# Reworked opening of the attention front and rebalanced tail of the FFN with its residual add

A Trainium2 kernel in raw Bass, reviewed for correctness before it was run.

## The reference

~~~python
import numpy as np
import jax
import jax.numpy as jnp
def _softmax(x, axis=-1):
    return jax.nn.softmax(x, axis=axis)
def _gelu(x):
    return jax.nn.gelu(x, approximate=True)
def _silu(x):
    return jax.nn.silu(x)
def _sigmoid(x):
    return jax.nn.sigmoid(x)
def _layernorm(x, axis=-1, eps=1e-05):
    m = jnp.mean(x, axis=axis, keepdims=True)
    v = jnp.var(x, axis=axis, keepdims=True)
    return (x - m) / jnp.sqrt(v + eps)
def _scatter_add(tgt, idx, src, axis=0):
    return tgt.at[idx].add(src)
def _segment_sum(src, seg, n):
    return jax.ops.segment_sum(src, seg, n)
kernel_name = 'mk_sandwich_d1_jaxref_r2_a9e720'
def setup_inputs(seed: int=0):
    np.random.seed(seed)
    _w = jnp.asarray
    def _L0_attn_setup():
        import jax, jax.numpy as jnp
        import numpy as np
        H = 16
        W = 128
        NEG = -1000000000.0
        key = jax.random.key(seed)
        k1, k2 = jax.random.split(key)
        x = jax.random.normal(k1, (4, 2048, 512), dtype=jnp.float32)
        w_qkv = jax.random.normal(k2, (512, 1536), dtype=jnp.float32) * 0.02
        return {'x': x, 'w_qkv': w_qkv}
    _L0_attn_in = _L0_attn_setup()
    def _L0_ffn_setup():
        import jax, jax.numpy as jnp
        import numpy as np
        B, S, H, F, E = (8, 1024, 512, 2048, 8)
        INIT_LAMBDA = 0.2
        key = jax.random.key(seed)
        ks = jax.random.split(key, 12)
        std = 0.02
        return {'hidden_states': jax.random.normal(ks[0], (B, S, H), jnp.float32), 'gate_w1': jax.random.normal(ks[1], (H, H), jnp.float32) * 0.01, 'gate_b1': jnp.zeros((H,), jnp.float32), 'gate_w2': jax.random.normal(ks[2], (E, H), jnp.float32) * 0.01, 'gate_b2': jnp.full((E,), INIT_LAMBDA, jnp.float32), 'W1': jax.random.normal(ks[3], (F, H), jnp.float32) * std, 'b1': jax.random.normal(ks[4], (F,), jnp.float32) * std, 'W2': jax.random.normal(ks[5], (H, F), jnp.float32) * std, 'b2': jax.random.normal(ks[6], (H,), jnp.float32) * std, 'TW1': jax.random.normal(ks[7], (E, F, H), jnp.float32) * std, 'Tb1': jax.random.normal(ks[8], (E, F), jnp.float32) * std, 'TW2': jax.random.normal(ks[9], (E, H, F), jnp.float32) * std, 'Tb2': jax.random.normal(ks[10], (E, H), jnp.float32) * std}
    _L0_ffn_in = _L0_ffn_setup()
    _d = {'L0_attn_x': _L0_attn_in['x'], 'L0_attn_w_qkv': _L0_attn_in['w_qkv'], 'L0_ffn_gate_w1': _L0_ffn_in['gate_w1'], 'L0_ffn_gate_b1': _L0_ffn_in['gate_b1'], 'L0_ffn_gate_w2': _L0_ffn_in['gate_w2'], 'L0_ffn_gate_b2': _L0_ffn_in['gate_b2'], 'L0_ffn_W1': _L0_ffn_in['W1'], 'L0_ffn_b1': _L0_ffn_in['b1'], 'L0_ffn_W2': _L0_ffn_in['W2'], 'L0_ffn_b2': _L0_ffn_in['b2'], 'L0_ffn_TW1': _L0_ffn_in['TW1'], 'L0_ffn_Tb1': _L0_ffn_in['Tb1'], 'L0_ffn_TW2': _L0_ffn_in['TW2'], 'L0_ffn_Tb2': _L0_ffn_in['Tb2']}
    _x0 = _d['L0_attn_x']
    _d['L0_attn_x'] = jax.random.normal(jax.random.fold_in(jax.random.key(seed), 1), (4, 2048, 512), dtype=_x0.dtype)
    del _x0
    return _d
def reference(L0_attn_x, L0_attn_w_qkv, L0_ffn_gate_w1, L0_ffn_gate_b1, L0_ffn_gate_w2, L0_ffn_gate_b2, L0_ffn_W1, L0_ffn_b1, L0_ffn_W2, L0_ffn_b2, L0_ffn_TW1, L0_ffn_Tb1, L0_ffn_TW2, L0_ffn_Tb2):
    def _L0_attn_ref(x, w_qkv):
        import jax, jax.numpy as jnp
        import numpy as np
        H = 16
        W = 128
        NEG = -1000000000.0
        B, L, D = x.shape
        E = D // H
        nw = L // W
        qkv = x @ w_qkv
        q, k, v = jnp.split(qkv, 3, axis=-1)
        def to_win(t):
            return t.reshape(B, L, H, E).transpose(0, 2, 1, 3).reshape(B, H, nw, W, E)
        q, k, v = map(to_win, (q, k, v))
        pad = lambda t: jnp.pad(t, ((0, 0), (0, 0), (1, 1), (0, 0), (0, 0)))
        kp, vp = (pad(k), pad(v))
        k_ctx = jnp.concatenate([kp[:, :, i:i + nw] for i in range(3)], axis=3)
        v_ctx = jnp.concatenate([vp[:, :, i:i + nw] for i in range(3)], axis=3)
        scale = E ** (-0.5)
        scores = jnp.einsum('bhnqe,bhnke->bhnqk', q * scale, k_ctx)
        key_pos = (jnp.arange(nw)[:, None] - 1) * W + jnp.arange(3 * W)[None, :]
        valid = (key_pos >= 0) & (key_pos < L)
        scores = jnp.where(valid[None, None, :, None, :], scores, NEG)
        attn = jax.nn.softmax(scores, axis=-1)
        out = jnp.einsum('bhnqk,bhnke->bhnqe', attn, v_ctx)
        return out.reshape(B, H, L, E).transpose(0, 2, 1, 3).reshape(B, L, D)
    def _L0_ffn_ref(hidden_states, gate_w1, gate_b1, gate_w2, gate_b2, W1, b1, W2, b2, TW1, Tb1, TW2, Tb2):
        import jax, jax.numpy as jnp
        import numpy as np
        B, S, H, F, E = (8, 1024, 512, 2048, 8)
        INIT_LAMBDA = 0.2
        x = hidden_states
        h = jax.nn.relu(jnp.einsum('bsh,oh->bso', x, gate_w1) + gate_b1)
        g = jnp.einsum('bso,eo->bse', h, gate_w2) + gate_b2
        g = g.mean(axis=1)
        mW1 = W1 + jnp.einsum('be,efh->bfh', g, TW1)
        mb1 = b1 + g @ Tb1
        mW2 = W2 + jnp.einsum('be,ehf->bhf', g, TW2)
        mb2 = b2 + g @ Tb2
        u = jax.nn.gelu(jnp.einsum('bsh,bfh->bsf', x, mW1) + mb1[:, None, :])
        out = jnp.einsum('bsf,bhf->bsh', u, mW2) + mb2[:, None, :]
        return out
    x = L0_attn_x
    x = x + _layernorm(_L0_attn_ref(_layernorm(x, axis=-1), L0_attn_w_qkv), axis=-1)
    x = x + _layernorm(_L0_ffn_ref(_layernorm(x, axis=-1), L0_ffn_gate_w1, L0_ffn_gate_b1, L0_ffn_gate_w2, L0_ffn_gate_b2, L0_ffn_W1, L0_ffn_b1, L0_ffn_W2, L0_ffn_b2, L0_ffn_TW1, L0_ffn_Tb1, L0_ffn_TW2, L0_ffn_Tb2), axis=-1)
    return x
_drawn_inputs = setup_inputs
def setup_inputs(seed=0):
    import zlib
    import numpy as np
    out = dict(_drawn_inputs(seed))
    spreads = {'L0_ffn_gate_b1': (0.0, 0.737), 'L0_ffn_gate_b2': (0.20000000298023224, 0.2)}
    factors = {'L0_ffn_gate_w1': 3.548, 'L0_ffn_Tb1': 4.153, 'L0_ffn_Tb2': 2.72}
    for name, (base, spread) in spreads.items():
        noise = np.random.default_rng([zlib.crc32(name.encode()), seed]).standard_normal(out[name].shape)
        drawn = base * np.exp(spread * noise) if base else spread * noise
        out[name] = jnp.asarray(drawn.astype(out[name].dtype))
    for name, factor in factors.items():
        out[name] = (out[name] * factor).astype(out[name].dtype)
    return out
~~~

## The kernel before

This version passed the check below.

Parts that the change does not touch are left out, as marked.

~~~python
from contextlib import ExitStack
import concourse.bass as bass
from concourse import mybir
ALU = mybir.AluOpType
ACT = mybir.ActivationFunctionType
AX_X = mybir.AxisListType.X
F32 = mybir.dt.float32
F32R = mybir.dt.float32r
P = 128
D = 512
HEADS = 16
E = D // HEADS
WIN = 128
BATCH, SEQ = 4, 2048
TOKENS = BATCH * SEQ
CH = 512
TILES = CH // P
CHUNKS = TOKENS // CH
EPS = 1e-5
QH = 4
QUADS = HEADS // QH
SCALE = float(E) ** -0.5
FF = 2048
EXPERTS = 8
RING = 9
W_RING = 4
# ... lines 27 to 34 left out
def attention_programs(nc, ident, eps, power, unused, x, w_qkv, qk_dram, v_dram, o_dram):
    KD = D // P
    PAIRS = CHUNKS // 2
    QKG = 2 * D // P
    GROUPS = QKG + TILES
    BANKS = 4
    SLOTS = 4
    W = SEQ // WIN
    ROUNDS = QUADS * BATCH
    HALF = W // 2
    STEPS = ROUNDS * HALF
    STACK = 3 * E
    AHEAD, LAG = 3, 2
    PROBS = 8
    TRIO = 3
    UNITS = 2 * QH
    FRONT = AHEAD * UNITS // GROUPS
    PIECES = (0, P, D, 2 * D, 3 * D)
    with ExitStack() as ctx:
        def sb(name, shape, dt, stack=ctx):
            return stack.enter_context(nc.sbuf_tensor("a_" + name, shape, dt))
        def psum(name, shape, stack=ctx):
            return stack.enter_context(nc.psum_tensor("a_" + name, shape, F32))
        def sem(name):
            return nc.alloc_semaphore("a_" + name)
# ... lines 60 to 79 left out
            rstd = sb("rstd", [P, TILES], F32, front_mem)
            std = sb("std", [P, TILES], F32, front_mem)
            moments = sb("moments", [P, TILES, 2], F32, front_mem)
            stats = sb("stats", [P, TILES, 6], F32, front_mem)
            turn = [psum(f"turn{i}", [P, CH], front_mem) for i in range(2)]
            acc = [psum(f"acc{i}", [P, CH], front_mem) for i in range(BANKS)]
        probs = sb("probs", [P, PROBS, QH, 3 * WIN], F32)
        v_sb = sb("v_sb", [P, W, QH * E], F32)
        total = sb("total", [P, 2, 2, QH, WIN], F32)
        out_t = sb("out_t", [P, 2, 3, WIN], F32)
        out = sb("out", [P, 2, 2, QH * E], F32)
        gate_front = dict(
            w_in=sb("gate_w_in", [P, KD, D], F32),
# ... lines 93 to 104 left out
        ps_out = psum("ps_out", [P, 3, WIN])
        w_loaded = [sem(f"w_loaded{i}") for i in range(len(PIECES) - 1)]
        w_hi_done = sem("w_hi_done")
        w_lo_done = sem("w_lo_done")
        front_const = sem("front_const")
        x_loaded = [sem(f"x_loaded{i}") for i in range(2)]
        stats_chain = sem("stats_chain")
        stats_seen = sem("stats_seen")
        stats_done = sem("stats_done")
        std_done = sem("std_done")
        rstd_done = sem("rstd_done")
        xn_done = sem("xn_done")
        turned = sem("turned")
# ... lines 118 to 143 left out
        out_stored = [sem(f"out_stored{i}") for i in range(2)]
        def rows(c):
            return bass.ds(c * CH, CH)
        def span(w):
# ... lines 148 to 163 left out
        def sync(sp, along):
            def load_x(i, p):
                src = x[rows(2 * i + p), :].rearrange("(t p) d -> p t d", p=P)
                sp.dma_start(x_in[:, p], src).then_inc(x_loaded[p], 16)
            def store_qk(i, p, g):
                c = 2 * i + p
# ... lines 170 to 179 left out
            def chunk(i, p, more=True):
                c = 2 * i + p
                if more:
                    sp.wait_ge(xn_done, c + 1)
                    load_x(i + 1, p)
                for g in range(QKG):
# ... lines 186 to 190 left out
            def store(g):
                sp.wait_ge(norm_done, g + 1)
                quad, at = divmod(2 * WIN * g, TOKENS)
                dst = o_dram[at:at + 2 * WIN, quad * QH * E:(quad + 1) * QH * E].rearrange("(w p) e -> p w e", p=P)
                sp.dma_start(dst, out[:, g % 2]).then_inc(out_stored[g % 2], 16)
            def row(g):
                sp.wait_ge(rows_done, g + 1)
                w = 2 * (g % HALF)
                for i in range(2):
                    sp.dma_start(q_st[STACK:STACK + 1, :, (w + i) * WIN:(w + i + 1) * WIN].bitcast(F32),
                                 max_rows[QH * i:QH * (i + 1), g % 2, :].bitcast(F32)).then_inc(rows_landed[g % 2], 16)
            load_x(0, 0)
            for i in range(len(PIECES) - 1):
                cols = slice(PIECES[i], PIECES[i + 1])
                if i == 1:
                    sp.wait_ge(x_loaded[0], 16)
                sp.dma_start(w_in[:, :, cols], w_qkv[:, cols].rearrange("(k p) n -> p k n", p=P)).then_inc(w_loaded[i], 16)
            load_x(0, 1)
# ... lines 209 to 218 left out
            for T in range(STEPS + LAG):
                if T == 2:
                    for s in range(SLOTS):
                        sp.wait_ge(qk_stored[s], 16 * (1 + CHUNKS * QKG // SLOTS))
                    for p in range(2):
                        sp.wait_ge(v_stored[p], 16 * QUADS * (1 + PAIRS))
                n, c = divmod((T - 2) // 2, 4)
                if T >= 2 and T % 2 == 0 and n + 1 < ROUNDS:
# ... lines 227 to 238 left out
                if T == 0:
                    sp.wait_ge(v_done, TILES * (CHUNKS + 1))
                    for p in range(2):
                        sp.wait_ge(v_stored[p], 16 * QUADS * 3)
                    for c in range(4):
                        load_v(0, c)
# ... lines 245 to 247 left out
        def gpsimd(pool, along):
            pool.memset(ident[:, :], 0.0).then_inc(front_const, 1)
            pool.memset(eps[:, :], EPS).then_inc(front_const, 1)
            pool.memset(power[:, :], -0.5).then_inc(front_const, 1)
# ... lines 252 to 262 left out
                pool.wait_ge(const_done, 2 + i)
            pool.memset(pick[:, :], 0.0).then_inc(const_done, 1)
            pool.wait_ge(const_done, 4)
            pool.affine_select(out=pick[:, :], in_=pick[:, :], compare_op=ALU.not_equal, fill=1.0,
                               base=0, pattern=[[-1, 2], [-E, QH]], channel_multiplier=1).then_inc(const_done, 1)
            pool.wait_ge(const_done, 5)
            pool.memset(k_st[STACK:STACK + 1, :, :].bitcast(F32), 1.0).then_inc(const_done, 1)
            def parts(m):
                w = m % W
                lo, hi = span(w)
                return [probs[:, (m - w + kb) % PROBS, :, (w - span(kb)[0]) * WIN:(w - span(kb)[0] + 1) * WIN]
                        for kb in range(lo, hi)]
            def first_two(g, i):
# ... lines 276 to 281 left out
                add = pool.tensor_tensor(total[:, g % 2, i], p[0], p[1], ALU.add)
                add.then_inc(part_summed if len(p) > 2 else summed, 1)
            def third(g, i):
                m = 2 * g + i
                lo, hi = span(m % W)
                p = parts(m)
                if len(p) > 2:
                    pool.wait_ge(exp_done, QH * (m - m % W + hi))
                    pool.wait_ge(part_summed, threes(m))
                    pool.tensor_tensor(total[:, g % 2, i], total[:, g % 2, i], p[2], ALU.add).then_inc(summed, 1)
            for g in range(STEPS):
                along(g)
# ... lines 294 to 301 left out
        def scalar(act, along):
            act.sem_inc(v_done, TILES)
            act.wait_ge(front_const, 4)
            def take_sqrt(n):
                act.wait_ge(stats_done, n)
                act.activation(std[:, :], moments[:, :, 1], ACT.Sqrt, bias=eps[:, :]).then_inc(std_done, 1)
            def xt_block(c, p, k):
                act.wait_ge(turned, KD * (c + 1) + k + 1)
                act.activation(xt_hi[:, p, k, :], turn[k % 2][:, :], ACT.Copy).then_inc(xt_hi_done, 1)
            def qk_group(i, p, g):
                c = 2 * i + p
                act.wait_ge(qk_stored[g % SLOTS], 16 * (2 * c + g // SLOTS + 1))
                act.wait_ge(acc_done, GROUPS * c + g + 1)
                act.activation(qk[:, g % SLOTS, 0, :], acc[g % BANKS][:, :], ACT.Copy).then_inc(qk_hi_done, 1)
            def v_tile(i, p, t):
                c = 2 * i + p
                act.wait_ge(v_stored[p], 16 * QUADS * (i + 1))
                act.wait_ge(acc_done, GROUPS * c + QKG + t + 1)
                act.activation(v[:, p, t, :], acc[(QKG + t) % BANKS][:, :],
                               ACT.Copy).then_inc(v_done, 1)
            def chunk(i, p, last=False, prefetch=False):
                c = 2 * i + p
                if not last:
# ... lines 325 to 333 left out
            def split_weights(i):
                cols = slice(PIECES[i], PIECES[i + 1])
                act.wait_ge(w_loaded[i], 16)
                act.activation(w_hi[:, :, cols], w_in[:, :, cols], ACT.Copy).then_inc(w_hi_done, 1)
            act.activation(unused[:, :], eps[:, :], ACT.Sqrt)
            take_sqrt(1)
            split_weights(0)
            for k in range(KD):
                xt_block(0, 0, k)
            for i in range(1, len(PIECES) - 1):
                split_weights(i)
            with act.Fori(0, PAIRS - 1) as i:
                chunk(i, 0)
                chunk(i, 1)
            for s in range(SLOTS):
                act.wait_ge(qk_stored[s], 16 * (1 + (SEQ // CH) * QKG // SLOTS))
            chunk(PAIRS - 1, 0, prefetch=True)
            act.activation(unused[:, :], eps[:, :], ACT.Exp)
            chunk(PAIRS - 1, 1, last=True)
            def weights(g, x):
# ... lines 354 to 360 left out
                act.activation(probs[:, m % PROBS, h, 0:(hi - lo) * WIN], ps_keys[x % TRIO][:, 0:(hi - lo) * WIN],
                               ACT.Exp, scale=SCALE).then_inc(exp_done, 1)
            def copy_out(g):
                act.wait_ge(pv_done, g + 1)
                if g >= 2:
                    act.wait_ge(out_turned, g - 1)
                act.activation(out_t[:, g % 2].rearrange("p w q -> p (w q)"),
                               ps_out[:, :, :].rearrange("p w q -> p (w q)"), ACT.Copy).then_inc(out_copied, 1)
            for T in range(STEPS + LAG):
                for x in range(3):
# ... lines 371 to 378 left out
        def vector(dve, along):
# ... lines 380 to 395 left out
            def xt_block(c, p, k):
                dve.wait_ge(xt_hi_done, KD * c + k + 1)
                dve.tensor_tensor(xt_lo[:, p, k, :], turn[k % 2][:, :], xt_hi[:, p, k, :],
                                  ALU.subtract).then_inc(xt_lo_done, 1)
            def qk_group(c, g):
                dve.wait_ge(qk_hi_done, QKG * c + g + 1)
                dve.tensor_tensor(qk[:, g % SLOTS, 1, :], acc[g % BANKS][:, :], qk[:, g % SLOTS, 0, :],
                                  ALU.subtract).then_inc(qk_lo_done, 1)
            def chunk(i, p):
                c = 2 * i + p
# ... lines 406 to 421 left out
            def copy_rows(g):
# ... lines 423 to 425 left out
                dve.tensor_copy(max_rows[:, g % 2, :], ps_turn[0:2 * QH, 0, :]).then_inc(rows_done, 1)
            def normalise(g):
                dve.wait_ge(out_turned, g + 1)
                dve.reciprocal(inv_sum[:, g % 2, :], ps_turn[:, 3, 0:2 * QH]).then_inc(inv_done, 1)
                dve.wait_ge(inv_done, g + 1)
                if g >= 2:
                    dve.wait_ge(out_stored[g % 2], 16 * (g // 2))
                dve.tensor_tensor(out[:, g % 2].rearrange("p w (h e) -> p (w h) e", h=QH),
                                  ps_turn[:, 1:3, :].rearrange("p w (h e) -> p (w h) e", h=QH),
                                  inv_sum[:, g % 2, :].unsqueeze(2).to_broadcast([P, 2 * QH, E]),
                                  ALU.mult).then_inc(norm_done, 1)
            take_stats(0, 0)
            normalise_x(0, 0)
            def split_weights(i):
                cols = slice(PIECES[i], PIECES[i + 1])
                dve.wait_ge(w_hi_done, i + 1)
                dve.tensor_tensor(w_lo[:, :, cols], w_in[:, :, cols], w_hi[:, :, cols], ALU.subtract).then_inc(w_lo_done, 1)
            split_weights(0)
            for k in range(KD):
                xt_block(0, 0, k)
            for i in range(1, len(PIECES) - 1):
                split_weights(i)
            with dve.Fori(0, PAIRS - 1) as i:
                chunk(i, 0)
                chunk(i, 1)
            chunk(PAIRS - 1, 0)
# ... lines 452 to 472 left out
        def tensor(pe, along):
            pe.sem_inc(turned, KD)
            pe.wait_ge(front_const, 4)
            def turn_block(c, p, k):
                pe.wait_ge(xn_done, c + 1)
                pe.wait_ge(xt_lo_done, KD * c + k + 1)
                for t in range(TILES):
                    mm = pe.transpose(turn[k % 2][:, t * P:(t + 1) * P], xn[:, t, k * P:(k + 1) * P], ident[:, :])
                mm.then_inc(turned, 1)
            def product(out, terms):
                for n, (lhs, rhs) in enumerate(terms):
# ... lines 484 to 552 left out
            def values(g):
# ... lines 554 to 563 left out
                for i in range(2):
# ... lines 565 to 567 left out
                    for kb in range(lo, hi):
                        col = (w - span(kb)[0]) * WIN
                        for h in range(QH):
                            pe.matmul(ps_out[h * E:(h + 1) * E, i, :], v_sb[:, kb, h * E:(h + 1) * E],
                                      probs[:, (m - w + kb) % PROBS, h, col:col + WIN],
                                      start=(kb == lo), stop=(kb == hi - 1), skip_group_check=True)
            def sums(g):
                for i in range(2):
                    pe.wait_ge(summed, 2 * g + i + 1)
                    for h in range(QH):
                        mm = pe.matmul(ps_out[h * E:(h + 1) * E, 2, :], ones[:, i, :], total[:, g % 2, i, h, :],
                                       start=(i == 0), stop=(i == 1), skip_group_check=True)
                mm.then_inc(pv_done, 1)
            def turn_out(g):
                pe.wait_ge(out_copied, g + 1)
                pe.wait_ge(rows_done, min(g + LAG + AHEAD, STEPS))
                if g >= 1:
                    pe.wait_ge(norm_done, g)
                for i in range(2):
                    pe.transpose(ps_turn[:, 1 + i, :], out_t[:, g % 2, i, :], ident[:, :])
# ... lines 588 to 591 left out
                    for s in units:
                        score(T + AHEAD, s)
            def all_keys(T, units):
                if there(T):
                    for x in units:
                        keys(T, x)
            for k in range(KD):
                turn_block(0, 0, k)
            for g in range(GROUPS):
                if g in (0, 1, QUADS, 2 * QUADS):
                    pe.wait_ge(w_lo_done, (0, 1, QUADS, 2 * QUADS).index(g) + 1)
                group(0, 0, g)
                if QKG - KD <= g < QKG:
                    turn_block(1, 1, g - (QKG - KD))
            chunk(0, 1)
            with pe.Fori(1, PAIRS - 1) as i:
# ... lines 608 to 686 left out
def gate_ffn_programs(nc, ident, eps, power, unused, front, ends, x, gate_w1, gate_b1, gate_w2, gate_b2, o_dram, b1, b2, tb1, tb2, mix_rows,
                      x1_dram, yh_dram, yl_dram, mb2_dram, out):
    KD = D // P
    BLOCKS = FF // P
    PER = SEQ // CH
    LOADS = EXPERTS + 1
    AHEAD = 2
# ... lines 694 to 697 left out
    STEPS, RUNS = len(steps), len(runs)
    START = units[0][2]
    LAST = RUNS - 1
    LATE = PER * (BATCH - 1)
    HALF_TILES = TILES // 2
    EARLY = 3
    PAIRS = QUADS * TOKENS // (2 * WIN)
    UNITS = 2 * QH
# ... lines 706 to 731 left out
    with ExitStack() as ctx:
        def sem(name):
            return nc.alloc_semaphore("e_" + name)
        def sb(name, shape, dt, stack=ctx):
            return stack.enter_context(nc.sbuf_tensor("e_" + name, shape, dt))
        def psum(name, shape, stack=ctx):
            return stack.enter_context(nc.psum_tensor("e_" + name, shape, F32))
# ... lines 739 to 838 left out
        shift_done = sem("shift_done")
        norm_done = sem("norm_done")
        late_norm_done = sem("late_norm_done")
        end_std_done = sem("end_std_done")
        end_rstd_done = sem("end_rstd_done")
        end_shift_done = sem("end_shift_done")
        end_scaled = sem("end_scaled")
        end_norm_done = sem("end_norm_done")
        end_low_added = sem("end_low_added")
        end_high_added = sem("end_high_added")
        added = sem("added")
        end_stored = sem("end_stored")
        out_stored = [sem(f"out_stored{i}") for i in range(PER)]
        load_half = half_loader(mix_rows, ring, ring_loaded, START)
        load_expert = expert_loader(mix_rows, ring, ring_loaded)
        def some(i):
            return (0, 1) if i == 0 else (1, BATCH)
        def biases_by(i):
            return 2 if i == 0 else 2 + BATCH
        def tokens(r):
            return slice(chunk_of(r) * CH, (chunk_of(r) + 1) * CH)
        closing = [r for r in range(RUNS) if closes(r)]
        def load_x1(eng, at):
            i = at % 2
            eng.dma_start(x1[:, i], x1_dram[tokens(closing[at]), :].rearrange("(t p) d -> p t d", p=P)).then_inc(x1_loaded[i], 16)
        def end_rows(t0, t1):
            at = chunk_of(LAST) * CH
            return out[at + t0 * P:at + t1 * P, :].rearrange("(t p) d -> p t d", p=P)
        def load_y(eng, b, q):
            rows = slice((PER * b + q) * CH, (PER * b + q + 1) * CH)
            for src, dst in ((yh_dram, y_hi), (yl_dram, y_lo)):
                eng.dma_start(dst[:, y_slot(q)].bitcast(F32),
                              src[:, rows].rearrange("(k p) t -> p k t", p=P)).then_inc(y_loaded[q], 16)
        def landed(c):
            return 16 * sum(2 if i < EARLY else 1 for i in range(c % 2, c + 1, 2))
        def load_rows(sp, dst, src, c, t0, t1, landing):
            at = c * CH
            sp.dma_start(dst[:, c % 2, t0:t1], src[at + t0 * P:at + t1 * P, :].rearrange("(t p) d -> p t d", p=P))\
              .then_inc(landing[c % 2], 16)
        def await_output(sp, c):
            if c >= 2:
# ... lines 880 to 905 left out
        def sync(sp):
# ... lines 907 to 939 left out
            for k in range(-2, CHUNKS):
# ... lines 941 to 951 left out
                if k == CHUNKS - 3:
# ... lines 953 to 955 left out
                    sp.wait_ge(x1_done, TILES * CHUNKS)
                    sp.wait_ge(turned, KD * CHUNKS)
                    for q in range(2):
                        sp.wait_ge(yt_stored[q], 32)
# ... lines 960 to 979 left out
                        load_bias(batch_of(run) + 1)
                    if s == last[run] + 4 and closes(run) and closed_before(run) + 2 < len(closing):
                        next_x1(closed_before(run))
            for run in range(RUNS):
                if last[run] + 4 >= STEPS and closes(run) and closed_before(run) + 2 < len(closing):
                    next_x1(closed_before(run))
            for t in range(HALF_TILES, TILES):
                sp.wait_ge(end_high_added, t - HALF_TILES + 1)
                sp.dma_start(end_rows(t, t + 1), sums[:, runs[LAST][1], t:t + 1, :]).then_inc(end_stored, 16)
            for q in range(PER):
                sp.wait_ge(out_stored[q], 16 * (BATCH - (q == runs[LAST][1])))
            sp.wait_ge(end_stored, 16 * TILES)
        def gate_root(pool, c, which):
            pool.wait_ge(c_stats_done[which], c + 1)
            if c and which == 0:
                pool.wait_ge(att_done, TILES * c)
            elif c:
                pool.wait_ge(y_done, c)
            pool.tensor_scalar(c_std[:, which, :], c_moments[:, which, :, 1], EPS, None, ALU.add).then_inc(c_std_done[which], 1)
            pool.wait_ge(c_std_done[which], c + 1)
            pool.tensor_tensor(c_rstd[:, which, :], c_std[:, which, :], power[:, :], ALU.pow).then_inc(c_rstd_done[which], 1)
        def gate_add(pool, c, t):
            p = c % 2
            if t == 0:
                pool.wait_ge(x_loaded[p], landed(c))
            pool.wait_ge(att_done, TILES * c + t + 1)
            pool.tensor_tensor(c_x1[:, p, t, :], c_x1[:, p, t, :], x_in[:, p, t, :], ALU.add).then_inc(x1_done, 1)
            if t == TILES - 1:
                pool.wait_ge(x1_done, TILES * (c + 1))
# ... lines 1009 to 1025 left out
        def gpsimd(pool):
# ... lines 1027 to 1030 left out
            def root(at):
                i = at % 2
                pool.wait_ge(stats_done, at + 1)
                pool.tensor_scalar(var[:, i, :], moments[:, i, :, 1], EPS, None, ALU.add).then_inc(var_done, 1)
                pool.wait_ge(var_done, at + 1)
                pool.tensor_tensor(rstd[:, i, :], var[:, i, :], power[:, :], ALU.pow).then_inc(rstd_done, 1)
                if at < LATE:
                    pool.wait_ge(rstd_done, at + 1)
                    pool.tensor_tensor(shift[:, i, 0, :], moments[:, i, :, 0], rstd[:, i, :], ALU.mult).then_inc(product_done, 1)
                    pool.wait_ge(product_done, at + 1)
                    pool.tensor_scalar(shift[:, i, 1, :], shift[:, i, 0, :], -1.0, None, ALU.mult).then_inc(shift_done, 1)
            def add_rows(at, t):
                if t == 0:
                    pool.wait_ge(x1_loaded[at % 2], 16 * (at // 2 + 1))
                if at < LATE:
                    pool.wait_ge(norm_done, TILES * at + t + 1)
                else:
                    pool.wait_ge(late_norm_done, TILES * (at - LATE) + t + 1)
                rows = sums[:, runs[closing[at]][1], t, :]
                pool.tensor_tensor(rows, rows, x1[:, at % 2, t, :], ALU.add).then_inc(added, 1)
            for at, r in enumerate(closing[:-1]):
                if at % PER == 0:
                    root(at)
                for t in range(TILES):
                    add_rows(at, t)
                    if t == 1 and at < LATE and (at + 1) % PER:
                        root(at + 1)
                pool.wait_ge(added, TILES * (at + 1))
                pool.dma_start(out[tokens(r), :].rearrange("(t p) d -> p t d", p=P), sums[:, runs[r][1]]).then_inc(out_stored[runs[r][1]], 16)
                if at >= LATE and at + 2 < len(closing):
                    root(at + 1)
            end = len(closing) - 1
            pool.wait_ge(x1_loaded[end % 2], 16 * (end // 2 + 1))
            for t in range(HALF_TILES):
                pool.wait_ge(end_scaled, t + 1)
                rows = sums[:, runs[LAST][1], t, :]
                pool.tensor_tensor(rows, rows, x1[:, end % 2, t, :], ALU.add).then_inc(end_low_added, 1)
        def turn_block(pe, c, k):
            if k == 0:
                pe.wait_ge(y_done, c + 1)
            if c:
                pe.wait_ge(lo_done, KD * (c - 1) + k + 1)
            elif k == 0:
                pe.wait_ge(ends["reduced"], UNITS * PAIRS)
            elif k == KD - 1:
                pe.wait_ge(ends["norm_done"], PAIRS)
            for t in range(TILES):
                mm = pe.transpose(turn[k][:, t * P:(t + 1) * P], c_y[:, c % 2, t, k * P:(k + 1) * P], ident[:, :])
            mm.then_inc(turned, 1)
        def gate_products(pe, c, m, k):
            p, cols = c % 2, slice(m * P, (m + 1) * P)
# ... lines 1082 to 1084 left out
            if k == KD - 1:
                mm.then_inc(gate_done, 1)
        def tensor_along(pe):
            def step(T):
# ... lines 1089 to 1243 left out
        def scalar(act):
# ... lines 1245 to 1267 left out
            def hidden_block(s):
# ... lines 1269 to 1271 left out
                b, j = divmod(blocks[s], BLOCKS)
                act.activation(u[:, s % 2, :], hid[s % 4][:, :], ACT.Gelu_apprx_tanh, bias=mb1[:, b, j:j + 1]).then_inc(gelu_done, 1)
                act.wait_ge(gelu_done, s + 1)
                if s >= 3:
                    act.wait_ge(used, TILES * (s - 2))
                act.activation(u_hi[:, s % 3, :], u[:, s % 2, :], ACT.Copy).then_inc(u_hi_done, 1)
                r = steps[s][0]
                if s == last[r] and closes(r) and b + 1 < BATCH:
                    load_y(act, b + 1, runs[r][1])
            def copy_out(r, t):
                act.wait_ge(used, TILES * last[r] + t + 1)
                if r == 0 and t == 0:
                    act.wait_ge(bias_done, biases_by(1))
                    for p in range(2):
                        act.wait_ge(yt_stored[p], 32 * CHUNKS // 2)
                if opens(r) and batch_of(r) and t == 0:
                    act.wait_ge(out_stored[runs[r][1]], 16 * batch_of(r))
                act.activation(sums[:, runs[r][1], t, :], acc[t][:, :], ACT.Copy).then_inc(copied, 1)
            def preload(r, t):
                if r:
# ... lines 1292 to 1296 left out
                else:
                    src = sums[:, runs[r][1], t, :]
                act.activation(acc[t][:, :], src, ACT.Copy).then_inc(preloaded, 1)
            def next_run(r):
                for t in range(TILES + 1):
                    if t < TILES:
                        copy_out(r, t)
                    if t and r + 1 < RUNS:
                        preload(r + 1, t - 1)
            def normalise(r):
                at = closed_before(r)
                act.wait_ge(shift_done, at + 1)
                for t in range(TILES):
                    rows = sums[:, runs[r][1], t, :]
                    act.activation(rows, rows, ACT.Identity, bias=shift[:, at % 2, 1, t:t + 1], scale=rstd[:, at % 2, t:t + 1]).then_inc(norm_done, 1)
            high(act, 0, KD - 1)
            take_sqrt(act, 2, 1)
            for j in range(KD):
# ... lines 1315 to 1365 left out
                    high_weights(n)
                for r in range(RUNS):
                    if s == last[r] + 3 and closes(r) and closed_before(r) < LATE:
                        normalise(r)
            end = closed_before(LAST)
            act.activation(unused[:, :], eps[:, :], ACT.Sqrt)
            act.wait_ge(stats_done, len(closing))
            act.activation(var[:, end % 2, :], moments[:, end % 2, :, 1], ACT.Sqrt, bias=eps[:, :]).then_inc(end_std_done, 1)
            act.wait_ge(end_shift_done, 1)
            for t in range(HALF_TILES):
                act.activation(sums[:, runs[LAST][1], t, :], acc[t][:, :], ACT.Identity, bias=shift[:, end % 2, 1, t:t + 1],
                               scale=rstd[:, end % 2, t:t + 1]).then_inc(end_scaled, 1)
            for t in range(HALF_TILES):
                act.wait_ge(end_low_added, t + 1)
                act.dma_start(end_rows(t, t + 1), sums[:, runs[LAST][1], t:t + 1, :]).then_inc(end_stored, 16)
        def stats_tile(dve, c, which, t):
            p = c % 2
            if t == 0 and which == 0:
                dve.wait_ge(loaded[p], landed(c))
            elif t == 0:
                dve.wait_ge(x1_done, TILES * (c + 1))
            rows = (c_x1 if which else att)[:, p]
            dve.bn_stats(c_stats[:, which, t, :], rows[:, t, :]).then_inc(chain[which], 1)
        def gather_stats(dve, c, which):
            for t in range(TILES):
                dve.wait_ge(chain[which], TILES * c + t + 1)
                mm = dve.bn_aggr(c_moments[:, which, t, :], c_stats[:, which, t, :])
            mm.then_inc(c_stats_done[which], 1)
        def take_stats(dve, c, which):
            for t in range(TILES):
                stats_tile(dve, c, which, t)
# ... lines 1397 to 1401 left out
        def make_shift(dve, c):
            if c:
                dve.wait_ge(att_done, TILES * c)
            dve.scalar_tensor_tensor(out=c_shift[:, :], in0=c_moments[:, 0, :, 0], scalar=-1.0, in1=c_rstd[:, 0, :],
                                     op0=ALU.mult, op1=ALU.mult).then_inc(c_shift_done, 1)
        def make_y(dve, c):
            if c >= 2:
                dve.wait_ge(turned, KD * (c - 1))
            for t in range(TILES):
                mm = dve.tensor_scalar(c_y[:, c % 2, t, :], c_x1[:, c % 2, t, :], c_moments[:, 1, t, 0:1],
                                       c_rstd[:, 1, t:t + 1], ALU.subtract, ALU.mult)
            mm.then_inc(y_done, 1)
        def low(dve, c, k):
            dve.wait_ge(hi_done, KD * c + k + 1)
            dve.tensor_tensor(yt_lo[:, c % 2, k, :], turn[k][:, :], yt_hi[:, c % 2, k, :], ALU.subtract).then_inc(lo_done, 1)
        def vector_along(dve):
            def step(T):
# ... lines 1419 to 1449 left out
        def vector(dve):
# ... lines 1451 to 1507 left out
            def low_hidden(s):
                dve.wait_ge(u_hi_done, s + 1)
                dve.tensor_tensor(u_lo[:, s % 3, :], u[:, s % 2, :], u_hi[:, s % 3, :], ALU.subtract).then_inc(u_lo_done, 1)
            def row_stats(r):
                at = closed_before(r)
                i = at % 2
                if 2 <= at < LATE + 2:
                    dve.wait_ge(norm_done, TILES * (at - 1))
                for t in range(TILES):
                    dve.wait_ge(copied, TILES * r + t + 1)
                    dve.bn_stats(stats[:, i, t, :], sums[:, runs[r][1], t, :]).then_inc(stats_chain, 1)
                for t in range(TILES):
                    dve.wait_ge(stats_chain, TILES * at + t + 1)
                    mm = dve.bn_aggr(moments[:, i, t, :], stats[:, i, t, :])
                mm.then_inc(stats_done, 1)
            def late_normalise(r):
                at = closed_before(r)
                i = at % 2
                dve.wait_ge(rstd_done, at + 1)
                for t in range(TILES):
                    rows = sums[:, runs[r][1], t, :]
                    dve.tensor_scalar(rows, rows, moments[:, i, t, 0:1], rstd[:, i, t:t + 1],
                                      ALU.subtract, ALU.mult).then_inc(late_norm_done, 1)
            def end_stats():
                i = closed_before(LAST) % 2
                for t in range(TILES):
                    dve.wait_ge(used, TILES * (STEPS - 1) + t + 1)
                    dve.bn_stats(stats[:, i, t, :], acc[t][:, :]).then_inc(stats_chain, 1)
                for t in range(TILES):
                    dve.wait_ge(stats_chain, TILES * (len(closing) - 1) + t + 1)
                    mm = dve.bn_aggr(moments[:, i, t, :], stats[:, i, t, :])
                mm.then_inc(stats_done, 1)
            def end_tiles():
                at = closed_before(LAST)
                i = at % 2
                dve.wait_ge(end_std_done, 1)
                dve.reciprocal(rstd[:, i, :], var[:, i, :]).then_inc(end_rstd_done, 1)
                dve.wait_ge(end_rstd_done, 1)
                dve.scalar_tensor_tensor(out=shift[:, i, 1, :], in0=moments[:, i, :, 0], scalar=-1.0, in1=rstd[:, i, :],
                                         op0=ALU.mult, op1=ALU.mult).then_inc(end_shift_done, 1)
                dve.wait_ge(x1_loaded[i], 16 * (at // 2 + 1))
                for t in range(HALF_TILES, TILES):
                    rows = sums[:, runs[LAST][1], t, :]
                    dve.tensor_scalar(rows, acc[t][:, :], moments[:, i, t, 0:1], rstd[:, i, t:t + 1],
                                      ALU.subtract, ALU.mult).then_inc(end_norm_done, 1)
                    dve.wait_ge(end_norm_done, t - HALF_TILES + 1)
                    dve.tensor_tensor(rows, rows, x1[:, i, t, :], ALU.add).then_inc(end_high_added, 1)
            dve.wait_ge(c_rstd_done[1], 2)
            make_y(dve, 1)
            low(dve, 0, KD - 1)
            take_stats(dve, 2, 1)
            invert(dve, 2, 1)
            make_y(dve, 2)
# ... lines 1561 to 1604 left out
            for s in range(STEPS):
                ready = ready_by(s)
                soon = [n for n in ready if blocks.index(n) <= s + AHEAD]
                for n in soon:
                    low_weights(n)
                for r in range(RUNS):
                    if s == last[r] + 1 and closes(r):
                        row_stats(r)
                    if s == last[r] + 2 and closes(r) and closed_before(r) >= LATE:
                        late_normalise(r)
                if 2 <= s and s + AHEAD < STEPS:
                    low_hidden(s + AHEAD)
                ops = list(range(upto[s - 1] if s else EXPERTS * START, upto[s]))
                for m in ops[:1]:
                    mix_both(m)
# ... lines 1620 to 1626 left out
def attention_and_mixed_ffn(nc, x, w_qkv, gate_w1, gate_b1, gate_w2, gate_b2, b1, b2, tb1, tb2, mix_rows, out):
    def scratch(name, shape):
        return nc.dram_tensor(name, shape, F32, kind="Internal").ap()
# ... lines 1630 to 1636 left out
    ident = nc.alloc_sbuf_tensor("ident", [P, P], F32).ap()
    const = nc.alloc_sbuf_tensor("const", [P, TILES + 2], F32).ap()
# ... lines 1639 to 1663 left out
def kernel(**inputs):
# ... lines 1665 to 1674 left out
    laid_out = {
# ... lines 1676 to 1682 left out
        "b2": np.tile(a["b2"][None, :], (P, 1)),
# ... lines 1684 to 1689 left out
    for name, value in laid_out.items():
        arrays[name] = np.ascontiguousarray(value)
        args.append(nc.dram_tensor(name, arrays[name].shape, mybir.dt.from_np(arrays[name].dtype), kind="ExternalInput").ap())
    args.append(nc.dram_tensor("out", (TOKENS, D), F32, kind="ExternalOutput").ap())
# ... lines 1694 to 1697 left out
~~~

## The change

The change shortens both ends of the kernel. At the start, the first token chunk is loaded in two halves so that its statistics begin earlier. Its four transposed blocks go to four separate PSUM banks, and the first product follows the blocks as they arrive. At the end, ScalarE normalises the second-to-last chunk. For the last chunk, ScalarE folds the shift into the residual rows, so one fused VectorE instruction per tile finishes the output, and the second-to-last chunk's store is split over two queues.

~~~diff
--- before.py
+++ after.py
@@ -82,8 +82,9 @@
             moments = sb("moments", [P, TILES, 2], F32, front_mem)
             stats = sb("stats", [P, TILES, 6], F32, front_mem)
             turn = [psum(f"turn{i}", [P, CH], front_mem) for i in range(2)]
             acc = [psum(f"acc{i}", [P, CH], front_mem) for i in range(BANKS)]
+            opening = [turn[0], turn[1], acc[2], acc[3]]
         probs = sb("probs", [P, PROBS, QH, 3 * WIN], F32)
         v_sb = sb("v_sb", [P, W, QH * E], F32)
         total = sb("total", [P, 2, 2, QH, WIN], F32)
         out_t = sb("out_t", [P, 2, 3, WIN], F32)
@@ -107,8 +108,9 @@
         w_hi_done = sem("w_hi_done")
         w_lo_done = sem("w_lo_done")
         front_const = sem("front_const")
         x_loaded = [sem(f"x_loaded{i}") for i in range(2)]
+        x_half_loaded = sem("x_half_loaded")
         stats_chain = sem("stats_chain")
         stats_seen = sem("stats_seen")
         stats_done = sem("stats_done")
         std_done = sem("std_done")
@@ -198,9 +200,12 @@
                 w = 2 * (g % HALF)
                 for i in range(2):
                     sp.dma_start(q_st[STACK:STACK + 1, :, (w + i) * WIN:(w + i + 1) * WIN].bitcast(F32),
                                  max_rows[QH * i:QH * (i + 1), g % 2, :].bitcast(F32)).then_inc(rows_landed[g % 2], 16)
-            load_x(0, 0)
+            for h, landing in enumerate((x_half_loaded, x_loaded[0])):
+                rows_of = slice(2 * h, 2 * h + 2)
+                sp.dma_start(x_in[:, 0, rows_of], x[2 * h * P:(2 * h + 2) * P, :].rearrange("(t p) d -> p t d", p=P))\
+                  .then_inc(landing, 16)
             for i in range(len(PIECES) - 1):
                 cols = slice(PIECES[i], PIECES[i + 1])
                 if i == 1:
                     sp.wait_ge(x_loaded[0], 16)
@@ -265,8 +270,9 @@
             pool.wait_ge(const_done, 4)
             pool.affine_select(out=pick[:, :], in_=pick[:, :], compare_op=ALU.not_equal, fill=1.0,
                                base=0, pattern=[[-1, 2], [-E, QH]], channel_multiplier=1).then_inc(const_done, 1)
             pool.wait_ge(const_done, 5)
+            pool.wait_ge(xn_done, 1)
             pool.memset(k_st[STACK:STACK + 1, :, :].bitcast(F32), 1.0).then_inc(const_done, 1)
             def parts(m):
                 w = m % W
                 lo, hi = span(w)
@@ -338,9 +344,10 @@
             act.activation(unused[:, :], eps[:, :], ACT.Sqrt)
             take_sqrt(1)
             split_weights(0)
             for k in range(KD):
-                xt_block(0, 0, k)
+                act.wait_ge(turned, KD + k + 1)
+                act.activation(xt_hi[:, 0, k, :], opening[k][:, :], ACT.Copy).then_inc(xt_hi_done, 1)
             for i in range(1, len(PIECES) - 1):
                 split_weights(i)
             with act.Fori(0, PAIRS - 1) as i:
                 chunk(i, 0)
@@ -433,17 +440,28 @@
                 dve.tensor_tensor(out[:, g % 2].rearrange("p w (h e) -> p (w h) e", h=QH),
                                   ps_turn[:, 1:3, :].rearrange("p w (h e) -> p (w h) e", h=QH),
                                   inv_sum[:, g % 2, :].unsqueeze(2).to_broadcast([P, 2 * QH, E]),
                                   ALU.mult).then_inc(norm_done, 1)
-            take_stats(0, 0)
+            dve.wait_ge(x_half_loaded, 16)
+            for t in range(TILES):
+                if t == 2:
+                    dve.wait_ge(x_loaded[0], 16)
+                dve.bn_stats(stats[:, t, :], x_in[:, 0, t, :]).then_inc(stats_chain, 1)
+            dve.wait_ge(stats_chain, TILES)
+            dve.sem_inc(stats_seen, 1)
+            for t in range(TILES):
+                taken = dve.bn_aggr(moments[:, t, :], stats[:, t, :])
+            taken.then_inc(stats_done, 1)
             normalise_x(0, 0)
             def split_weights(i):
                 cols = slice(PIECES[i], PIECES[i + 1])
                 dve.wait_ge(w_hi_done, i + 1)
                 dve.tensor_tensor(w_lo[:, :, cols], w_in[:, :, cols], w_hi[:, :, cols], ALU.subtract).then_inc(w_lo_done, 1)
             split_weights(0)
             for k in range(KD):
-                xt_block(0, 0, k)
+                dve.wait_ge(xt_hi_done, k + 1)
+                dve.tensor_tensor(xt_lo[:, 0, k, :], opening[k][:, :], xt_hi[:, 0, k, :],
+                                  ALU.subtract).then_inc(xt_lo_done, 1)
             for i in range(1, len(PIECES) - 1):
                 split_weights(i)
             with dve.Fori(0, PAIRS - 1) as i:
                 chunk(i, 0)
@@ -594,12 +612,22 @@
             def all_keys(T, units):
                 if there(T):
                     for x in units:
                         keys(T, x)
+            pe.wait_ge(xn_done, 1)
             for k in range(KD):
-                turn_block(0, 0, k)
-            for g in range(GROUPS):
-                if g in (0, 1, QUADS, 2 * QUADS):
+                for t in range(TILES):
+                    mm = pe.transpose(opening[k][:, t * P:(t + 1) * P], xn[:, t, k * P:(k + 1) * P], ident[:, :])
+                mm.then_inc(turned, 1)
+            pe.wait_ge(w_lo_done, 1)
+            for k in range(KD):
+                pe.wait_ge(xt_lo_done, 2 + k + 1)
+                pe.matmul(acc[0][:, :], w_hi[:, k, 0:P], xt_hi[:, 0, k, :], start=(k == 0), stop=False)
+                pe.matmul(acc[0][:, :], w_hi[:, k, 0:P], xt_lo[:, 0, k, :], start=False, stop=False)
+                mm = pe.matmul(acc[0][:, :], w_lo[:, k, 0:P], xt_hi[:, 0, k, :], start=False, stop=(k == KD - 1))
+            mm.then_inc(acc_done, 1)
+            for g in range(1, GROUPS):
+                if g in (1, QUADS, 2 * QUADS):
                     pe.wait_ge(w_lo_done, (0, 1, QUADS, 2 * QUADS).index(g) + 1)
                 group(0, 0, g)
                 if QKG - KD <= g < QKG:
                     turn_block(1, 1, g - (QKG - KD))
@@ -841,12 +869,10 @@
         late_norm_done = sem("late_norm_done")
         end_std_done = sem("end_std_done")
         end_rstd_done = sem("end_rstd_done")
         end_shift_done = sem("end_shift_done")
-        end_scaled = sem("end_scaled")
-        end_norm_done = sem("end_norm_done")
-        end_low_added = sem("end_low_added")
-        end_high_added = sem("end_high_added")
+        end_shifted = sem("end_shifted")
+        end_added = sem("end_added")
         added = sem("added")
         end_stored = sem("end_stored")
         out_stored = [sem(f"out_stored{i}") for i in range(PER)]
         load_half = half_loader(mix_rows, ring, ring_loaded, START)
@@ -857,8 +883,12 @@
             return 2 if i == 0 else 2 + BATCH
         def tokens(r):
             return slice(chunk_of(r) * CH, (chunk_of(r) + 1) * CH)
         closing = [r for r in range(RUNS) if closes(r)]
+        def on_scalar(at):
+            return at < LATE or at == len(closing) - 2
+        def scalar_order(at):
+            return min(at, LATE)
         def load_x1(eng, at):
             i = at % 2
             eng.dma_start(x1[:, i], x1_dram[tokens(closing[at]), :].rearrange("(t p) d -> p t d", p=P)).then_inc(x1_loaded[i], 16)
         def end_rows(t0, t1):
@@ -982,14 +1012,19 @@
                         next_x1(closed_before(run))
             for run in range(RUNS):
                 if last[run] + 4 >= STEPS and closes(run) and closed_before(run) + 2 < len(closing):
                     next_x1(closed_before(run))
-            for t in range(HALF_TILES, TILES):
-                sp.wait_ge(end_high_added, t - HALF_TILES + 1)
+            for t in range(0, TILES, 2):
+                sp.wait_ge(end_added, t + 1)
                 sp.dma_start(end_rows(t, t + 1), sums[:, runs[LAST][1], t:t + 1, :]).then_inc(end_stored, 16)
+            ahead = closing[-2]
+            at = chunk_of(ahead) * CH
+            sp.wait_ge(added, TILES * (len(closing) - 1))
+            sp.dma_start(out[at + 2 * P:at + CH, :].rearrange("(t p) d -> p t d", p=P), sums[:, runs[ahead][1], 2:TILES])\
+              .then_inc(end_stored, 16)
             for q in range(PER):
                 sp.wait_ge(out_stored[q], 16 * (BATCH - (q == runs[LAST][1])))
-            sp.wait_ge(end_stored, 16 * TILES)
+            sp.wait_ge(end_stored, 16 * (TILES + 1))
         def gate_root(pool, c, which):
             pool.wait_ge(c_stats_done[which], c + 1)
             if c and which == 0:
                 pool.wait_ge(att_done, TILES * c)
@@ -1033,39 +1068,41 @@
                 pool.wait_ge(stats_done, at + 1)
                 pool.tensor_scalar(var[:, i, :], moments[:, i, :, 1], EPS, None, ALU.add).then_inc(var_done, 1)
                 pool.wait_ge(var_done, at + 1)
                 pool.tensor_tensor(rstd[:, i, :], var[:, i, :], power[:, :], ALU.pow).then_inc(rstd_done, 1)
-                if at < LATE:
+                if on_scalar(at):
                     pool.wait_ge(rstd_done, at + 1)
                     pool.tensor_tensor(shift[:, i, 0, :], moments[:, i, :, 0], rstd[:, i, :], ALU.mult).then_inc(product_done, 1)
-                    pool.wait_ge(product_done, at + 1)
+                    pool.wait_ge(product_done, scalar_order(at) + 1)
                     pool.tensor_scalar(shift[:, i, 1, :], shift[:, i, 0, :], -1.0, None, ALU.mult).then_inc(shift_done, 1)
             def add_rows(at, t):
                 if t == 0:
                     pool.wait_ge(x1_loaded[at % 2], 16 * (at // 2 + 1))
-                if at < LATE:
-                    pool.wait_ge(norm_done, TILES * at + t + 1)
+                if on_scalar(at):
+                    pool.wait_ge(norm_done, TILES * scalar_order(at) + t + 1)
                 else:
                     pool.wait_ge(late_norm_done, TILES * (at - LATE) + t + 1)
                 rows = sums[:, runs[closing[at]][1], t, :]
                 pool.tensor_tensor(rows, rows, x1[:, at % 2, t, :], ALU.add).then_inc(added, 1)
+            def send_rows(pool, r, t0, t1):
+                q, at = runs[r][1], chunk_of(r) * CH
+                pool.dma_start(out[at + t0 * P:at + t1 * P, :].rearrange("(t p) d -> p t d", p=P), sums[:, q, t0:t1])\
+                    .then_inc(out_stored[q], 16)
             for at, r in enumerate(closing[:-1]):
                 if at % PER == 0:
                     root(at)
                 for t in range(TILES):
                     add_rows(at, t)
                     if t == 1 and at < LATE and (at + 1) % PER:
                         root(at + 1)
+                    if t == 1 and at == len(closing) - 2:
+                        pool.wait_ge(added, TILES * at + 2)
+                        send_rows(pool, r, 0, 2)
                 pool.wait_ge(added, TILES * (at + 1))
-                pool.dma_start(out[tokens(r), :].rearrange("(t p) d -> p t d", p=P), sums[:, runs[r][1]]).then_inc(out_stored[runs[r][1]], 16)
+                if at < len(closing) - 2:
+                    send_rows(pool, r, 0, TILES)
                 if at >= LATE and at + 2 < len(closing):
                     root(at + 1)
-            end = len(closing) - 1
-            pool.wait_ge(x1_loaded[end % 2], 16 * (end // 2 + 1))
-            for t in range(HALF_TILES):
-                pool.wait_ge(end_scaled, t + 1)
-                rows = sums[:, runs[LAST][1], t, :]
-                pool.tensor_tensor(rows, rows, x1[:, end % 2, t, :], ALU.add).then_inc(end_low_added, 1)
         def turn_block(pe, c, k):
             if k == 0:
                 pe.wait_ge(y_done, c + 1)
             if c:
@@ -1304,9 +1341,9 @@
                     if t and r + 1 < RUNS:
                         preload(r + 1, t - 1)
             def normalise(r):
                 at = closed_before(r)
-                act.wait_ge(shift_done, at + 1)
+                act.wait_ge(shift_done, scalar_order(at) + 1)
                 for t in range(TILES):
                     rows = sums[:, runs[r][1], t, :]
                     act.activation(rows, rows, ACT.Identity, bias=shift[:, at % 2, 1, t:t + 1], scale=rstd[:, at % 2, t:t + 1]).then_inc(norm_done, 1)
             high(act, 0, KD - 1)
@@ -1368,16 +1405,18 @@
                     if s == last[r] + 3 and closes(r) and closed_before(r) < LATE:
                         normalise(r)
             end = closed_before(LAST)
             act.activation(unused[:, :], eps[:, :], ACT.Sqrt)
+            normalise(closing[-2])
             act.wait_ge(stats_done, len(closing))
             act.activation(var[:, end % 2, :], moments[:, end % 2, :, 1], ACT.Sqrt, bias=eps[:, :]).then_inc(end_std_done, 1)
             act.wait_ge(end_shift_done, 1)
-            for t in range(HALF_TILES):
-                act.activation(sums[:, runs[LAST][1], t, :], acc[t][:, :], ACT.Identity, bias=shift[:, end % 2, 1, t:t + 1],
-                               scale=rstd[:, end % 2, t:t + 1]).then_inc(end_scaled, 1)
-            for t in range(HALF_TILES):
-                act.wait_ge(end_low_added, t + 1)
+            act.wait_ge(x1_loaded[end % 2], 16 * (end // 2 + 1))
+            for t in range(TILES):
+                rows = x1[:, end % 2, t, :]
+                act.activation(rows, rows, ACT.Identity, bias=shift[:, end % 2, 1, t:t + 1]).then_inc(end_shifted, 1)
+            for t in range(1, TILES, 2):
+                act.wait_ge(end_added, t + 1)
                 act.dma_start(end_rows(t, t + 1), sums[:, runs[LAST][1], t:t + 1, :]).then_inc(end_stored, 16)
         def stats_tile(dve, c, which, t):
             p = c % 2
             if t == 0 and which == 0:
@@ -1544,15 +1583,12 @@
                 dve.reciprocal(rstd[:, i, :], var[:, i, :]).then_inc(end_rstd_done, 1)
                 dve.wait_ge(end_rstd_done, 1)
                 dve.scalar_tensor_tensor(out=shift[:, i, 1, :], in0=moments[:, i, :, 0], scalar=-1.0, in1=rstd[:, i, :],
                                          op0=ALU.mult, op1=ALU.mult).then_inc(end_shift_done, 1)
-                dve.wait_ge(x1_loaded[i], 16 * (at // 2 + 1))
-                for t in range(HALF_TILES, TILES):
-                    rows = sums[:, runs[LAST][1], t, :]
-                    dve.tensor_scalar(rows, acc[t][:, :], moments[:, i, t, 0:1], rstd[:, i, t:t + 1],
-                                      ALU.subtract, ALU.mult).then_inc(end_norm_done, 1)
-                    dve.wait_ge(end_norm_done, t - HALF_TILES + 1)
-                    dve.tensor_tensor(rows, rows, x1[:, i, t, :], ALU.add).then_inc(end_high_added, 1)
+                for t in range(TILES):
+                    dve.wait_ge(end_shifted, t + 1)
+                    dve.scalar_tensor_tensor(out=sums[:, runs[LAST][1], t, :], in0=acc[t][:, :], scalar=rstd[:, i, t:t + 1],
+                                             in1=x1[:, i, t, :], op0=ALU.mult, op1=ALU.add).then_inc(end_added, 1)
             dve.wait_ge(c_rstd_done[1], 2)
             make_y(dve, 1)
             low(dve, 0, KD - 1)
             take_stats(dve, 2, 1)
@@ -1609,9 +1645,9 @@
                     low_weights(n)
                 for r in range(RUNS):
                     if s == last[r] + 1 and closes(r):
                         row_stats(r)
-                    if s == last[r] + 2 and closes(r) and closed_before(r) >= LATE:
+                    if s == last[r] + 2 and closes(r) and not on_scalar(closed_before(r)):
                         late_normalise(r)
                 if 2 <= s and s + AHEAD < STEPS:
                     low_hidden(s + AHEAD)
                 ops = list(range(upto[s - 1] if s else EXPERTS * START, upto[s]))
~~~

## The check

The check is the build for the chip, then a run in the instruction-level simulator with its race detector on. The run must end, and the outputs must be finite and agree with the reference within bounds. The ways it can end:

A. it passes
B. a data race: two accesses to the same memory (SBUF, PSUM or DRAM) that nothing orders, a PSUM bank conflict among them
C. a semaphore race: a wait that different increments can meet, or an increment or clear that is not ordered with a wait and can change what the wait sees
D. deadlock or hang: instructions wait on each other for ever, whether the build finds the cycle, the simulator stops, or the run times out
E. NaN or inf turns up in an output or on the way
F. wrong values: finite, but they differ from the reference by more than the check allows
G. a read of memory that was never written or still holds another tile's data, or an access out of bounds
H. the build refuses the kernel: no space, an operand or instruction that the hardware rules do not allow, or a check of the builder such as low-precision accumulation
I. the chip stops the program with an error

## The review, before the run

**Opening banks.**
- `opening = [turn[0], turn[1], acc[2], acc[3]]` is four distinct 2 KiB banks, so PE can transpose all four blocks without a wait.
- PE next writes `acc[2]`, `acc[3]` in groups 2 and 3, and `turn[0]` in `turn_block(1, 1, 0)`.
- Before any of these it has run `pe.wait_ge(xt_lo_done, 2 + k + 1)` up to 6.
- The old `turn_block` waits (1, 2, 3, 4 over two banks) imply that `xt_lo_done` starts at 2 at most, so 6 means all four subtractions are done.
- Each subtraction waited for ScalarE's copy through `xt_hi_done`, so both readers are ordered before reuse.

**Opening counts.**
- `turned` starts at `KD`, so `KD + k + 1` equals the old `KD * (c + 1) + k + 1`.
- `xt_hi_done` is waited at `k + 1`, as before for chunk 0.
- The hand-written group 0 raises `acc_done` once, which `qk_group` expects.
- It uses weight columns `0:P`, which is piece 0, after `w_lo_done` 1. Groups 1, 4 and 8 keep waits 2, 3 and 4.
- `start` and `stop` each occur once in `acc[0]`, and nothing else writes that bank meanwhile.

**Half loads.**
- The halves have separate semaphores. Tiles 0 and 1 follow `x_half_loaded`; tiles 2 and 3 follow `x_loaded[0]`.
- `x_loaded[0]` still gains 16 for this chunk, so later counts hold. The reload follows `xn_done`.

**Pool wait.** `pool.wait_ge(xn_done, 1)` delays only the `k_st` memset. The pool has already raised `front_const`, the only constant that the shown opening waits for. A hidden early wait on the last `const_done` could deadlock, but that semaphore serves the attention constants.

**Chunk 14 on ScalarE** (16 closings, `LATE` = 12).
- `on_scalar` selects 0 to 11 and 14, and `scalar_order(14)` is 12.
- `product_done` and `shift_done` reach 13, as waited. `norm_done` runs from 49 to 52, matching `TILES * 12 + t + 1`.
- Chunks 12 and 13 still use `late_norm_done`, up to 8. Chunk 14 is excluded from `late_normalise`, so it is normalised once.
- The pool calls `root(14)` after chunk 13, before `add_rows(14, 0)`. ScalarE normalises 14 after its step loop; nothing that `root(14)` needs waits for that.
- Chunk 14 uses slot 0 of `moments`, `rstd` and `shift`, and chunk 15 uses slot 1, so the tail overwrites nothing live.
- ScalarE writes `sums` in place only after `shift_done`, which follows VectorE's statistics.

**Last chunk.**
- `x1_loaded[1]` counts eight loads, or 128, equal to `16 * (15 // 2 + 1)`. That load follows chunk 13's pool adds through the slot-reuse path.
- ScalarE rewrites `x1` after this wait and `end_shift_done`; VectorE reads tile `t` after `end_shifted` `t + 1`.
- The result is `acc * rstd + (x1 - mean * rstd)`, algebraically the same value.
- The fused instruction has one PSUM tensor input, and ScalarE no longer reads those banks.
- VectorE now writes `sums` tiles 0 and 1 too. Their earlier accesses are ordered through preload, PE and `used`, as for tiles 2 and 3 before.

**Stores.**
- `sp` sends tiles 0 and 2 at `end_added` 1 and 3; ScalarE sends 1 and 3 at 2 and 4.
- The pool sends chunk 14's first half after `added` 58, and `sp` sends its second half after 60.
- `end_stored` gets 5 × 16, which matches `16 * (TILES + 1)`. `out_stored` for chunk 14's slot still reaches 64.
- The DRAM rows are disjoint and complete.

**Numerics.** The reordered sums and the fused tail are fp32 rounding changes only. The Identity activations used in the tail are already used elsewhere in this kernel.

**Least trusted place:** the reuse of `acc[2]` and `acc[3]` together with the hidden body of `group`, whose g = 0 trip is now bypassed. Nothing that a later group needs appears to come from that trip beyond `acc_done` and the order behind the four subtractions, both of which the hand-written group 0 gives.

A 88%, B 4%, C 2%, D 2%, E 0.5%, F 1.5%, G 0.5%, H 1%, I 0.5%.

Forecast: A

## The result

The version passed the check. It also gave the right result on a Trainium2 chip.

## Why

The check passed and the chip gave the right result. No earlier try and no run with a part left out is shown. The ordering below comes from reading the lines, and every "would" is not run.

**Four opening banks.** PE fills all of `opening = [turn[0], turn[1], acc[2], acc[3]]` without waiting between blocks.
- Each bank is read by ScalarE's copy into `xt_hi`, then by VectorE's subtraction, which waits `dve.wait_ge(xt_hi_done, k + 1)`.
- PE passes `pe.wait_ge(xt_lo_done, 2 + k + 1)` for k = 0 to 3, ending at 6. The old waits 1, 2, 3, 4 over two banks fit a start value of 2, so 6 means four subtractions.
- The later writes to `acc[2]`, `acc[3]` and `turn` come after that in PE's own order. Meanwhile group 0 uses only `acc[0]`.

Putting `acc[0]` in the list at any place but the first would have let group 0 write a bank still being read, since its first product waits for the first subtraction alone. The Trainium skill's PSUM page says that such an access pair in one bank and quadrant is a collision.

**Group 0 by hand.** It raises `acc_done` once, uses `start=(k == 0)` and `stop=(k == KD - 1)` once each, and reads columns `0:P` after `w_lo_done` 1. A forgotten `mm.then_inc(acc_done, 1)` would have left every later `acc_done` wait one short.

**Half loads.** Tiles 0 and 1 wait on `x_half_loaded`, tiles 2 and 3 on `x_loaded[0]`. With one shared semaphore, 16 could be met by increments from both transfers before either had landed. The DMA page of the Trainium skill describes this.

**Renumbered counts for chunk 14.** Chunks are numbered here by their place in `closing`. There are 16 closings and `LATE` is 12. ScalarE now normalises 0 to 11 and 14.
- `product_done` and `shift_done` therefore end at 13, and `scalar_order(14) + 1` is 13.
- `norm_done` ends at 52, and the pool's waits for this chunk run from 49 to 52.
- `rstd_done` still counts every root, so its wait rightly stays at `at + 1`, that is 15.

Keeping `at + 1` in the `product_done` wait would have asked for 15 of 13 and stopped the pool. Renumbering `rstd_done` too would have let `root(14)` pass on an older increment.

**Slot reuse for chunk 14.** `root(14)` writes slot 0 of `shift`, last read by ScalarE for chunk 10. The pool had waited for all of that chunk's `norm_done` in `add_rows`. Slot 0 of `rstd` was last read by `late_normalise` for chunk 12, which precedes `row_stats` for chunk 14 on VectorE. `root(14)` waits for the latter through `stats_done`.

**The tail.**
- ScalarE changes `x1` only after `end_shift_done` and `x1_loaded`; VectorE reads each tile after `end_shifted`.
- The fused operation gives acc·rstd + (x1 − mean·rstd), with one tensor input in PSUM.
- `end_added` reaches 1 to 4 in VectorE's order; the stores wait for 1 and 3 on SP and for 2 and 4 on ScalarE.
- `end_stored` receives five stores, 80, and the last wait is `16 * (TILES + 1)`. The old figure of 64 would have let SP finish with 16 increments still outstanding, from one store or from several.

**Not settled.** The bodies of `group`, `normalise_x` and `next_x1` are not printed. The start value of `xt_lo_done` is inferred. Why the pool waits for `xn_done` before the `k_st` memset is not shown; the pass shows that it caused no deadlock and no other failure that the check looks for.

## On a chip

A simulator pass leaves open real engine and DMA timing. Bank conflicts are among the races that the check looks for; the PSUM page of the Trainium skill says that the hardware reports a collision as an error rather than stalling. Here the chip gave the right result, which closes the question for the runs made but does not measure whether either end became faster; nothing shown gives a timing.

## The review in hindsight

The forecast was right. The deciding steps were counting the two sequences that now differ, "`product_done` and `shift_done` reach 13, as waited", and tying the bank reuse to PE's last wait, "so 6 means all four subtractions are done".

One step was thinner than it reads: "Chunk 14 uses slot 0 of `moments`, `rstd` and `shift`, and chunk 15 uses slot 1, so the tail overwrites nothing live." It separates 14 from 15 but does not name slot 0's earlier readers. Outside the pool, the last are ScalarE for chunk 10 and VectorE for chunk 12. The printed `norm_done` waits in `add_rows` and the order of `late_normalise` for chunk 12 before the `bn_stats` of `row_stats` for chunk 14, with the `stats_chain` waits there (for `moments`) and the pool's `stats_done` wait (for `rstd`), close it.

## What to carry to other kernels

When one item of a series moves to another engine, recount every semaphore that only some items raise, and leave alone those that every item still raises; here 13 and 15 both had to be right for the same chunk. When a buffer is borrowed for a one-time opening, find the last reader and the wait that its next writer has already passed. When one DMA is split in two, give each half that is waited for separately its own semaphore, and raise the final store count to match.
